# A change to a kernel

A Trainium2 kernel in raw Bass. Each change is traced through the code before it is run; then its result is given, and at the end why.

## The inputs

From the reference program:

~~~python
kernel_name = 'mk_xattn_ffn_d2_seqx_r8_a9daf9'
~~~

The reference program's inputs, by name, type and shape:

~~~text
x: float32 [4, 256, 256]
ctx_512: float32 [4, 256, 64]
L0_xattn_W: float32 [1, 128]
L0_xattn_b: float32 [1]
L0_ffn_gate_weight: float32 [8, 256]
L0_ffn_gate_up_weights: float32 [8, 352, 256]
L0_ffn_down_weights: float32 [8, 256, 176]
L0_ffn_shared_gate_up: float32 [704, 256]
L0_ffn_shared_down: float32 [256, 352]
L1_xattn_Wq: float32 [64, 64]
L1_xattn_Wk: float32 [64, 64]
L1_xattn_gamma_raw: float32 []
L1_ffn_gate_weight: float32 [64, 256]
L1_ffn_w_gate: float32 [64, 256, 96]
L1_ffn_w_up: float32 [64, 256, 96]
L1_ffn_w_down: float32 [64, 96, 256]
~~~

## The kernel

This version passes the check below. Parts that the changes do not touch are left out, as marked.

~~~python
from contextlib import ExitStack
import concourse.bass as bass
from concourse import mybir
F32 = mybir.dt.float32
F32R = mybir.dt.float32r
I32 = mybir.dt.int32
ALU = mybir.AluOpType
ACT = mybir.ActivationFunctionType
AX = mybir.AxisListType
P = 128
B, N, H = 4, 256, 256
D = 64
TILES = B * N // P
TPB = N // P
KH = H // P
# ... lines 16 to 23 left out
GU = KH * 2 * P
# ... lines 25 to 31 left out
E1, K1, F1 = 64, 8, 96
CAP = 192
SH = CAP // 2
MORE = -(-(B * N) // CAP)
BIG = float(1 << 20)
RANK_BITS = 10
RING = 4
# ... lines 39 to 44 stand in the diff
          [1, 0, 1, 0, 1, 1, 1, 1, 1, 0, 1, 1, 0, 1],
          [1, 0, 1, 0, 1, 1, 1, 1, 1, 0, 2, 1, 0, 0]]
LEARN_AT = [NCH - 1, NCH - 1, NCH - 1, NCH - 2]
assert all(sum(v) == ROUNDS8 for v in ROUNDS)
class Steps:
    def __init__(self, eng, sem, base=0):
        self.eng, self.sem, self.base, self.n = eng, sem, base, 0
    def add(self, ins):
        ins.then_inc(self.sem, 1)
        self.n += 1
    def wait(self):
        self.eng.wait_ge(self.sem, self.base + self.n)
    def link(self, *ins):
        for i in ins:
            self.add(i)
        self.wait()
def build(nc, ctxT_d, xp_d, small_d, qk_d, gu_d, dn_d, w1_d, wd_d, out):
    es = ExitStack()
    with es:
        def sb(name, shape, dt=F32, scope=es):
# ... lines 65 to 75 stand in the diff
        iota64 = sb("iota64", [P, E1])
        neg_half = sb("neg_half", [P, TILES])
        x1 = sb("x1", [P, TILES, H])
        small = sb("small", [P, KH * E0 + KH * E1 + 2])
        gate0T = small[:, 0:KH * E0].rearrange("p (k e) -> p k e", k=KH)
        gate1T = small[:, KH * E0:KH * (E0 + E1)].rearrange("p (k e) -> p k e", k=KH)
        gam0 = small[:, KH * (E0 + E1):KH * (E0 + E1) + 1]
        b_in = small[:, KH * (E0 + E1) + 1:KH * (E0 + E1) + 2]
# ... lines 84 to 90 left out
        ring = sb("ring", [P, RING * (4 * KH * F1 + 2 * H)])
        def two_kinds(name, shape):
            with ExitStack() as first:
                plain = sb(name, shape, F32, first)
            return plain, sb(name + "_r", shape, F32R)
        w_gu, w_lo = two_kinds("w_gu", [P, NCH, KH, 2, P])
        w_hi = sb("w_hi", [P, NCH, KH, 2, P], F32R)
        w_dn = sb("w_dn", [P, NCH, H])
# ... lines 99 to 114 left out
        combT = sb("combT", [P, B * N])
        sim = sb("sim", [P, TILES, N])
        sim_t = sb("sim_t", [P, TILES, N])
        simw = sb("simw", [P, TPB, N])
        v8 = sb("v8", [P, B, TPB, 8])
        AS = sb("AS", [P, 2 * TPB, N])
        A, S = AS[:, 0:TPB, :], AS[:, TPB:2 * TPB, :]
        silu = sb("silu", [P, BANKS, N])
        silu_c = sb("silu_c", [P, BANKS, N])
        hid = sb("hid", [P, HIDS, N])
        x2 = sb("x2", [P, TPB, H])
        st2 = sb("st2", [P, TPB, 6])
        mv2 = sb("mv2", [P, TPB, 2])
        sm = sb("sm", [P, 4, TPB])
        vt = sb("vt", [P, 2, TPB])
# ... lines 130 to 136 stand in the diff
        chosen = sb("chosen", [P, TPB, E1])
        chosen_sum = sb("chosen_sum", [P, E1])
        keyed = sb("keyed", [P, TPB, E1])
        top_key = sb("top_key", [P, TPB, K1])
        key_i = sb("key_i", [P, TPB, K1], I32)
        exp_i = sb("exp_i", [P, TPB, K1], I32)
        ovf = sb("ovf", [P, TPB, K1])
# ... lines 144 to 159 stand in the diff
        rank_all = sb("rank_all", [P, TILES, K1])
        exp_all = sb("exp_all", [P, TILES, K1])
# ... lines 162 to 167 left out
        clamp = sb("clamp", [P, TILES, K1])
# ... lines 169 to 172 left out
        level_hits = sb("level_hits", [1, RING, K1])
        level_count = sb("level_count", [1, RING])
        sends = sb("sends", [1, 2, RING], I32)
        level_row = sb("level_row", [1, K1], I32)
# ... lines 177 to 183 stand in the diff
                 for i in range(K1 - LATE)]
        cnt64 = sb("cnt64", [P, E1])
# ... lines 186 to 192 stand in the diff
        W2, X2 = 2 * 4 * KH * F1, 2 * KH * CAP
        w1_hi, w1_lo = [flat_hi[:, n * W2:(n + 1) * W2].rearrange("p (a f) -> p a f", a=2) for n in range(2)]
        xsT_hi, xsT_lo = [flat_hi[:, 2 * W2 + n * X2:2 * W2 + (n + 1) * X2]
                          .rearrange("p (n k s) -> p n k s", n=2, k=KH) for n in range(2)]
# ... lines 197 to 203 left out
        def comb_cols(b):
            if b in (0, 3):
                return bank[5][:, N:2 * N]
            return bank[6][:, (b - 1) * N:b * N]
        consts = sem("consts")
        ld_ctx = sem("ld_ctx")
        ld_x = [sem(f"ld_x{i}") for i in range(B)]
# ... lines 211 to 224 left out
        simt_ready = sem("simt_ready")
# ... lines 226 to 269 left out
        zeros_ready = sem("zeros_ready")
        zero_fill = sem("zero_fill")
# ... lines 272 to 278 stand in the diff
        w1_high = sem("w1_high")
        w1_ready = sem("w1_ready")
# ... lines 281 to 283 left out
        y1_done = sem("y1_done")
        ys_ready = sem("ys_ready")
# ... lines 286 to 288 left out
        chosen_counted = sem("chosen_counted")
        more_ready = sem("more_ready")
# ... lines 291 to 304 stand in the diff
        sent_more = sem("sent_more")
        block = es.enter_context(nc.Block())
# ... lines 307 to 312 left out
        def _(sp):
            def dma(dst, src, s):
                return sp.dma_start(dst, src).then_inc(s, 16)
            dma(ctxT[:, :], ctxT_d, ld_ctx)
            for b in range(B):
                dma(x1[:, b * TPB:(b + 1) * TPB, :].rearrange("p t h -> p (t h)"), xp_d[b], ld_x[b])
            for i, (c0, c1) in enumerate(GU_PARTS):
                dma(w_gu[:, c0:c1, :, :, :].rearrange("p c k g f -> p c (k g f)"),
                    gu_d[c0:c1].rearrange("c p f -> p c f"), ld_gu[i])
                if i == 0:
                    dma(w_dn[:, :, :].rearrange("p c h -> p (c h)"), dn_d, ld_dn)
            def load_weights(p, a):
                dma(w1_pair(a), w1_d[bass.ds(p, 1)].rearrange("a q f -> (a q) f"), ld_w1[a])
                dma(wd_sb[:, a, :, :].rearrange("p n h -> p (n h)"),
                    wd_d[bass.ds(p, 1)].rearrange("a f h -> (a f) h"), ld_w1[a])
            sp.wait_ge(zeros_ready, 2)
            for a in range(FILLS):
# ... lines 330 to 347 stand in the diff
                        load_rows(a, a)
                if isinstance(r, int):
                    for p in range(E1 // 2 - RING):
# ... lines 351 to 375 stand in the diff
                need = [sp.value_load(sends[0:1, n, a:a + 1], min_val=SENT_LEVEL, max_val=SENT_LEVEL * K1 // 2)
                        for n in range(2)]
                for n in range(2):
                    sp.wait_ge(sent_last[n], need[n])
                load_rows(a, a)
# ... lines 381 to 386 stand in the diff
            again = sp.value_load(more[0:1, 0:1], min_val=0, max_val=1)
            with sp.If(again):
                with sp.Fori(1, MORE) as r:
                    sp.wait_ge(y1_done, r * E1)
                    for a in range(RING):
# ... lines 392 to 397 stand in the diff
        def _(pool):
# ... lines 399 to 402 left out
            pool.iota(iota64[:, :], pattern=[[1, E1]], base=0, channel_multiplier=0,
                      allow_small_or_imprecise_dtypes=True).then_inc(consts, 1)
            pool.memset(ones[:, :], 1.0).then_inc(consts, 1)
            pool.wait_ge(pool_steps, 4)
            pool.affine_select(out=ident[:, :], in_=ident[:, :], compare_op=ALU.not_equal, fill=1.0, base=0,
                               pattern=[[-1, P]], channel_multiplier=1).then_inc(consts, 1)
# ... lines 409 to 415 stand in the diff
            def scaled(g):
                b, c = divmod(g, NCH)
                pool.wait_ge(silu_ready, g + 1)
                pool.tensor_tensor(silu_c[:, g % BANKS, :], silu[:, g % BANKS, :], combT[:, b * N:(b + 1) * N],
# ... lines 420 to 426 stand in the diff
                    scatter(q * TPB + n // K1, n % K1, sent)
# ... lines 428 to 443 left out
            done = 0
# ... lines 445 to 450 stand in the diff
                            pool.wait_ge(combT_ready, 1)
# ... lines 452 to 456 left out
                    if b > 0 and c in (1, 4):
# ... lines 458 to 463 stand in the diff
                    elif b > 1 and done < TPB * K1 and c < 13:
# ... lines 465 to 472 left out
            q = B - 1
# ... lines 474 to 477 left out
            pool.wait_ge(slot_ready, B)
            for lv in range(K1):
                if lv >= 2:
                    pool.wait_ge(sent_last[lv % 2], lv // 2 * SENT_LEVEL)
                for t in range(TPB):
                    scatter(q * TPB + t, K1 - 1 - lv, sent_last[lv % 2])
# ... lines 484 to 523 stand in the diff
                with pool.Fori(1, MORE) as r:
                    with pool.Fori(0, TILES) as j:
                        pool.sem_clear(idled)
                        pool.wait_ge(staged, 2 * ((r - 1) * TILES + j + 1))
# ... lines 528 to 536 stand in the diff
            pe.wait_ge(ld_ctx, 16)
# ... lines 538 to 549 left out
            def similarity(b):
# ... lines 551 to 553 left out
                if b == 3:
                    pe.wait_ge(simt_ready, 2)
                for t in range(TPB):
                    j = b * TPB + t
                    i = pe.matmul(sim_bank[b][:, t * N:(t + 1) * N], qT[:, j * P:(j + 1) * P],
                                  kT[:, b * N:(b + 1) * N], start=True, stop=True)
                i.then_inc(sim_done, 1)
            def turn_xn(b):
                pe.wait_ge(xn_ready, TPB * (b + 1))
                if b == 1:
                    pe.wait_ge(simt_ready, B)
# ... lines 565 to 653 left out
            for g in range(B * NCH):
# ... lines 655 to 658 left out
                if b == 0:
                    if c == 2:
                        pe.wait_ge(combx_ready, 1)
                        turn_comb(0)
                        pe.wait_ge(simt_ready, 1)
# ... lines 664 to 692 left out
            down(B * NCH - 3)
            down(B * NCH - 2)
            turn_A(B - 1)
            down(B * NCH - 1)
            turn_xn3(B - 1)
            logits1(B - 1)
            ranks(B - 1)
# ... lines 700 to 707 left out
            def turn_rows(r, i, u):
                a, n = u // 2 % RING, u % 2
                if n == 0:
                    pe.wait_ge(ld_xs[a], (r * NI + i + u // UN + 1) * 16)
                if not (isinstance(r, int) and isinstance(i, int) and r == 0 and i == 0 and u < 2):
                    pe.wait_ge(xsT_ready, r * E1 + i * UN + u - 1)
# ... lines 714 to 720 stand in the diff
                a, n = u // 2, u % 2
                if n == 0:
                    pe.wait_ge(w1_ready, r * (E1 // 2) + i * RING + a + 1)
                if warm:
                    pe.wait_ge(hid1_ready, r * E1 + i * UN + u - 1)
                pe.wait_ge(xsT_ready, r * E1 + i * UN + u + 1)
                for g in range(2):
                    o = bank[n][0:F1, g * CAP:(g + 1) * CAP]
                    for k in range(KH):
                        c = ((n * 2 + g) * KH + k) * F1
# ... lines 731 to 733 left out
                        ins = pe.matmul(o, low, xsT_hi[:, n, k, :], start=False, stop=(k == KH - 1))
                ins.then_inc(gu1_done, 1)
            def down1(r, i, u, warm):
                a, n = u // 2 % RING, u % 2
                pe.wait_ge(hid1_ready, r * E1 + i * UN + u + 1)
                if warm:
                    pe.wait_ge(ys_ready, r * E1 + i * UN + u - 1)
                for h in range(2):
                    ins = pe.matmul(bank[2 + n][0:SH, h * H:(h + 1) * H], hid1[:, n, h * SH:(h + 1) * SH],
                                    wd_sb[:, a, n, :], start=True, stop=True)
                ins.then_inc(y1_done, 1)
# ... lines 745 to 775 left out
            again = pe.value_load(more[0:1, 0:1], min_val=0, max_val=1)
# ... lines 777 to 780 left out
        def _(act):
            def dma(dst, src, s):
                return act.dma_start(dst, src).then_inc(s, 16)
# ... lines 784 to 794 left out
            def take_sim(b):
# ... lines 796 to 798 left out
                act.activation(dst[1], sim_bank[b][:, :], ACT.Tanh, scale=0.5 * SIM_SCALE).then_inc(simt_ready, 1)
# ... lines 800 to 813 left out
            def scale_simt(b):
                act.wait_ge(gam_ready, 1)
                act.wait_ge(simt_ready, B)
# ... lines 817 to 838 left out
            def keep_comb(b0, b1):
                n0, n1 = comb_cols(b0), comb_cols(b1)
                act.wait_ge(comb_tr, b1 + 1)
                if b0 == b1:
                    act.copy(combT[:, b0 * N:(b0 + 1) * N], n0).then_inc(combT_ready, 1)
                else:
                    act.copy(combT[:, b0 * N:(b1 + 1) * N], bank[6][:, :]).then_inc(combT_ready, 1)
# ... lines 846 to 863 left out
            for g in range(B * NCH):
# ... lines 865 to 867 left out
                act.activation(silu[0:m, g % BANKS, :], gu_bank[g % BANKS][0:m, 0:N], ACT.Silu).then_inc(silu_ready, 1)
# ... lines 869 to 907 left out
            affine2(B - 1, (1,))
            normal3(B - 1, (1,))
            keep_xn3T(B - 1)
            keep_logits(B - 1)
            act.wait_ge(wexp_in, 1)
            act.activation(lg_all[:, :, :], lg_all[:, :, :], ACT.Exp).then_inc(wexp_ready, 1)
            def gate(r, i, u):
                n = u % 2
                act.wait_ge(gu1_done, r * E1 + i * UN + u + 1)
                act.activation(silu1[:, n, :], bank[n][0:F1, 0:CAP], ACT.Silu).then_inc(silu1_ready, 1)
# ... lines 918 to 924 stand in the diff
            def rows_high(r, i, u):
                n = u % 2
                act.wait_ge(xs_tr, r * E1 + i * UN + u + 1)
                act.copy(xsT_hi[:, n, :, :].rearrange("p k s -> p (k s)"), bank[6 + n][:, 0:KH * CAP])\
                   .then_inc(xsT_high, 1)
            def weights_high(r, i, a):
                act.wait_ge(ld_w1[a % RING], (r * NI + i + a // RING + 1) * 32)
                act.copy(w1_hi[:, a % 2, :], w1_pair(a % RING)).then_inc(w1_high, 1)
            def step(r, i, u, last=False):
                gate(r, i, u)
                if u % 2 == 0 and (u < UN - 2 or not last):
                    weights_high(r, i, u // 2 + 1)
                if not (u == 0 and isinstance(i, int) and i == 0):
                    take(r, i, u - 1)
                if u < UN - 2 or not last:
                    rows_high(r, i, u + 2)
            def experts(r):
# ... lines 942 to 944 left out
                if isinstance(r, int):
# ... lines 946 to 959 left out
            again = act.value_load(more[0:1, 0:1], min_val=0, max_val=1)
# ... lines 961 to 964 left out
        def _(dve):
# ... lines 966 to 1004 left out
            def route_in(n, j0, j1):
# ... lines 1006 to 1009 left out
                dve.tensor_tensor(pr0[:, j0:j1, :], lg0[:, j0:j1, :],
                                  top0[:, j0:j1, 0:1].to_broadcast([P, j1 - j0, E0]), ALU.subtract).then_inc(pr0_in, 1)
# ... lines 1012 to 1014 left out
            def route_out(n, j0, j1):
# ... lines 1016 to 1021 left out
                dve.tensor_copy(comb_x[:, j0:j1, :, :].rearrange("p t e q -> p (t e) q"),
                                eq0[:, j0:j1, :].rearrange("p t e -> p (t e)").unsqueeze(2)
                                .to_broadcast([P, (j1 - j0) * E0, Q0])).then_inc(combx_ready, 1)
# ... lines 1025 to 1035 left out
            def learned(b):
                if b == 0:
                    dve.wait_ge(simt_scaled, B)
# ... lines 1039 to 1076 left out
            def find_slots(q):
                now = slice(q * TPB, (q + 1) * TPB)
# ... lines 1079 to 1083 left out
                s.link(dve.tensor_scalar(exp_i[:, :, :], key_i[:, :, :], RANK_BITS, None, ALU.logical_shift_right))
                s.link(dve.scalar_tensor_tensor(out=rank_all[:, now, :], in0=exp_i[:, :, :],
                                                scalar=-float(1 << RANK_BITS), in1=key_i[:, :, :],
                                                op0=ALU.mult, op1=ALU.add),
# ... lines 1088 to 1094 stand in the diff
                for t in range(TPB):
                    s.link(dve.tensor_tensor(chosen_sum[:, :], chosen_sum[:, :], chosen[:, t, :], ALU.add))
            def plan_slots(s):
                s.link(dve.tensor_scalar(valid[:, :, :], rank_all[:, :, :], float(CAP), None, ALU.is_lt),
# ... lines 1099 to 1106 stand in the diff
            dve.wait_ge(ld_small, 16)
            s.link(dve.tensor_scalar(b_half[:, :], b_in, 0.5, None, ALU.mult))
# ... lines 1109 to 1123 left out
            for b in range(2, B):
# ... lines 1125 to 1212 left out
            dve.tensor_reduce(level_max[:, :], level_bank[0:2 * K1, P:2 * P], AX.X, ALU.max).then_inc(level_max_ready, 1)
# ... lines 1214 to 1216 left out
            s.link(*[dve.scalar_tensor_tensor(out=level_hits[:, a, :], in0=level_bank[0:1, 2 * P + K1:2 * P + 2 * K1],
                                              scalar=-float(2 * a + 1), in1=ones[0:1, 0:K1], op0=ALU.is_ge,
                                              op1=ALU.mult, accum_out=level_count[:, a:a + 1])
                     for a in range(RING)])
            s.link(*[dve.tensor_scalar(sends[:, n, :], level_count[:, :], float(1 - n), None, ALU.add)
# ... lines 1222 to 1224 left out
            for n in range(2):
                dve.tensor_scalar(sends[:, n, :], sends[:, n, :], float(SENT_LEVEL), float(SENT_LEVEL),
                                  ALU.mult, ALU.max).then_inc(sends_ready, 1)
            dve.wait_ge(count_done, 1)
            s.link(dve.scalar_tensor_tensor(out=cnt64[:, :], in0=iota64[:, :], scalar=-float(1 << RANK_BITS),
                                            in1=bank[4][:, 0:E1], op0=ALU.mult, op1=ALU.add))
            s.link(dve.tensor_reduce(cnt[:, :], cnt64[:, :], AX.X, ALU.max))
            dve.tensor_scalar(more[:, :], cnt[:, :], float(CAP + 1), None, ALU.is_gt).then_inc(more_ready, 1)
            s.link(dve.tensor_copy(max_all[:, :], top_all[:, :, 0]))
            dve.tensor_tensor(lg_all[:, :, :], lg_all[:, :, :], max_all[:, :].unsqueeze(2).to_broadcast([P, TILES, E1]),
                              ALU.subtract).then_inc(wexp_in, 1)
            plan_slots(s)
            s.link(dve.tensor_copy(level_row[:, :], level_bank[0:1, 2 * P:2 * P + K1]))
# ... lines 1238 to 1246 stand in the diff
                dve.wait_ge(xsT_high, r * E1 + i * UN + u + 1)
                high, low = [v[:, n, :, :].rearrange("p k s -> p (k s)") for v in (xsT_hi, xsT_lo)]
                dve.tensor_tensor(low, bank[6 + n][:, 0:KH * CAP], high.bitcast(F32), ALU.subtract)\
                   .then_inc(xsT_ready, 1)
            def weights_low(r, i, a):
# ... lines 1252 to 1257 stand in the diff
                dve.tensor_tensor(hid1[:, n, :], silu1[:, n, :], bank[n][0:F1, CAP:2 * CAP], ALU.mult)\
                   .then_inc(hid1_ready, 1)
            def pick(s, j, u):
                if u == 0:
                    s.link(dve.tensor_scalar(exp_j[:, :, :], exp_all[:, bass.ds(j, 1), :], 1.0, None, ALU.mult),
                           dve.tensor_scalar(lg_j[:, :, :], lg_all[:, bass.ds(j, 1), :], 1.0, None, ALU.mult))
                elif u < UN - 1:
                    ks = range(0, 2) if u == 1 else range(u, u + 1)
                    for k in ks:
                        s.add(dve.scalar_tensor_tensor(out=junk[:, k, :], in0=iota64[:, :],
# ... lines 1268 to 1271 left out
                else:
                    s.link(dve.scalar_tensor_tensor(out=junk[:, u, :], in0=iota64[:, :],
                                                    scalar=exp_j[:, 0, u:u + 1], in1=lg_j[:, 0, :],
                                                    op0=ALU.is_equal, op1=ALU.mult, accum_out=top_j[:, 0, u:u + 1]))
                    s.link(dve.tensor_scalar(top_all[:, bass.ds(j, 1), :], top_j[:, :, :], 1.0, None, ALU.mult))
            def experts(r):
                first = isinstance(r, int)
# ... lines 1279 to 1281 left out
                if first:
                    dve.wait_ge(wexp_ready, 1)
                    ps = Steps(dve, pick_steps)
                    for v in range(E1):
                        i, u = divmod(v, UN)
                        hidden1(r, i, u)
                        if v < E1 - 2:
# ... lines 1289 to 1294 stand in the diff
                    for u in range(UN):
# ... lines 1296 to 1304 stand in the diff
                        rows_low(r, NI - 1, u + 2)
            def combine(r):
                dve.sem_clear(acc_steps)
                steps = Steps(dve, acc_steps)
# ... lines 1309 to 1318 stand in the diff
                        if last:
# ... lines 1320 to 1324 left out
            dve.sem_clear(acc_steps)
            ws = Steps(dve, acc_steps)
            ws.link(dve.tensor_reduce(wsum[:, :], top_all[:, :, :], AX.X, ALU.add))
            ws.link(dve.reciprocal(wsum[:, :], wsum[:, :]))
            ws.link(dve.tensor_tensor(top_all[:, :, :], top_all[:, :, :],
                                      wsum[:, :].unsqueeze(2).to_broadcast([P, TILES, K1]), ALU.mult))
# ... lines 1331 to 1333 left out
            again = dve.value_load(more[0:1, 0:1], min_val=0, max_val=1)
            with dve.If(again):
                with dve.Fori(1, MORE) as r:
                    dve.wait_ge(out_done, r * 16 * TILES)
                    dve.memset(cnt[:, :], 0.0)
                    dve.sem_clear(plan_steps)
                    s2 = Steps(dve, plan_steps)
                    s2.link(dve.tensor_scalar(rank_all[:, :, :], rank_all[:, :, :], -float(CAP), None, ALU.add))
                    plan_slots(s2)
                    s2.link(dve.tensor_tensor(w_now[:, :, :], valid[:, :, :], top_all[:, :, :], ALU.mult))
                    s2.link(dve.tensor_scalar(ovf_all[:, :, :], valid[:, :, :], -BIG, BIG, ALU.mult, ALU.add),
                            dve.scalar_tensor_tensor(out=slf_all[:, :, :], in0=exp_all[:, :, :], scalar=float(CAP),
                                                     in1=clamp[:, :, :], op0=ALU.mult, op1=ALU.add))
                    s2.link(dve.tensor_tensor(slf_all[:, :, :], slf_all[:, :, :], ovf_all[:, :, :], ALU.add))
                    with dve.Fori(0, TILES) as j:
                        for n in range(2):
# ... lines 1350 to 1356 stand in the diff
                    experts(r)
                    combine(r)
_INS = ['ctx', 'x', 'small', 'qk', 'gate_up0', 'down0', 'gate_up1', 'down1']
def kernel(**inputs):
# ... lines 1361 to 1366 left out
    def turned(gate):
        return gate.T.reshape(KH, P, -1).transpose(1, 0, 2).reshape(P, -1)
    def column(a):
        return _np.broadcast_to(a.reshape(1, 1), (P, 1))
    small = _np.concatenate([turned(v['L0_ffn_gate_weight']), turned(v['L1_ffn_gate_weight']),
                             column(v['L1_xattn_gamma_raw']), column(v['L0_xattn_b'])], axis=1)
    W = v['L0_xattn_W']
    qk = _np.concatenate([v['L1_xattn_Wq'].T, v['L1_xattn_Wk'].T, W[:, :D].T,
                          _np.broadcast_to(W[:, D:].T, (D, P))], axis=1)
    shared = _np.zeros((2, NSH * P, H), f32)
    shared[:, :FS] = v['L0_ffn_shared_gate_up'].reshape(2, FS, H)
    routed = v['L0_ffn_gate_up_weights'].reshape(E0, 2, Q0, RJ, H).transpose(1, 3, 0, 2, 4).reshape(2, RJ * P, H)
# ... lines 1379 to 1400 left out
~~~

## The check

Each version is built for the chip and then run in the instruction-level simulator with its race detector on. The run must end, and the outputs must be finite and agree with the reference within bounds. A version can fail by a data race, a semaphore race, a deadlock, NaN or inf, wrong values, a read of memory that it has not written, or a refusal by the build. The simulator fills memory that was never written with NaN and refuses most reads of bytes that still belong to an earlier tile. The race detector takes semaphore waits and drains, with what follows from them, as order. Queue order serves between TensorE's matmuls and transposes, except in the row-tile case below; on another engine it does not order a compute instruction's write after an earlier compute instruction's read, whatever the distance. It also counts as data races, when nothing orders them, two engines on one PSUM bank and 32-partition quadrant, reads included; two matmuls from different row tiles of one tiling mode into one bank and quadrant; and two Pool instructions in which different Q7 cores both read or both write the same 16 partitions, the cores being counted from each operand's start partition. A wait on an engine's compute instruction covers its earlier compute instructions. Most reads of SBUF or PSUM bytes last written under another tensor's name are refused, padding included.

## Change 1, to the kernel above

~~~diff
--- before.py
+++ after.py
@@ -39,6 +39,8 @@
 UN = 2 * RING
 NI = E1 // UN
 SENT_LEVEL = 16 * TPB
+HX = H + K1 + 1
+PAIRS = E1 // 2
 LOWEST = -3.0e38
 ROUNDS = [[0, 0, 1, 1, 1, 1, 1, 1, 1, 1, 0, 0, 1, 1],
           [1, 0, 1, 0, 1, 1, 1, 1, 1, 0, 1, 1, 0, 1],
@@ -65,11 +67,11 @@
             return scope.enter_context(nc.sbuf_tensor(name, shape, dt))
         def sem(name):
             return es.enter_context(nc.semaphore(name))
-        xs_dram = nc.dram_tensor("slots_in", [E1 * CAP, H], F32, kind="Internal").ap()
+        xs_dram = nc.dram_tensor("slots_in", [E1 * CAP, HX], F32, kind="Internal").ap()
         fill = xs_dram.rearrange("(a p q) h -> a p (q h)", p=P, q=8)
         FILLS = fill.shape[0]
-        ys_dram = nc.dram_tensor("slots_out", [E1 * CAP, H], F32, kind="Internal").ap()
-        fill_out = ys_dram.rearrange("(a p q) h -> a p (q h)", p=P, q=8)
+        z_dram = nc.dram_tensor("levels_out", [K1 * B * N, H], F32, kind="Internal").ap()
+        z_level = z_dram.rearrange("(a p q) h -> a p (q h)", a=K1, p=P)
         ident = sb("ident", [P, P])
         ones = sb("ones", [P, P])
         before = sb("before", [P, P])
@@ -130,7 +132,8 @@
         x3 = sb("x3", [P, TILES, H])
         adj = x3
         xnT = x3[:, :, :].rearrange("p (b k) n -> p b k n", k=KH)
-        xn3_all = sb("xn3_all", [P, TILES, H])
+        rows3 = sb("rows3", [P, TILES, HX])
+        xn3_all = rows3[:, :, 0:H]
         xn3T = sb("xn3T", [P, KH, N])
         lg_all = sb("lg_all", [P, TILES, E1])
         lgr = sb("lgr", [P, TPB, E1])
@@ -144,16 +147,21 @@
         slf = sb("slf", [P, TPB, K1])
         slot = sb("slot", [P, TILES, K1], I32)
         junk = comb_x[:, :, :, :].rearrange("p t e q -> p (t e q)").rearrange("p (n e) -> p n e", e=E1)
-        gath5 = sb("gath5", [P, TILES, H])
-        zeros = gath5[:, :, :].rearrange("p t h -> p (t h)")
+        zeros = sb("zeros", [P, 8 * HX])[:, :]
+        gath5 = zeros[:, 0:TILES * H].rearrange("p (t h) -> p t h", t=TILES)
         flat_ring = ring[:, :]
         W1, WD = RING * 4 * KH * F1, RING * 2 * H
         def w1_pair(a):
             return flat_ring[:, a * W1 // RING:(a + 1) * W1 // RING]
         wd_sb = flat_ring[0:F1, W1:W1 + WD].rearrange("p (a n h) -> p a n h", a=RING, n=2)
         flat_gu = w_gu[:, :, :, :, :].rearrange("p c k g f -> p (c k g f)")
-        xs_sb = flat_gu[0:SH, 0:RING * 4 * H].rearrange("p (a n s h) -> p a n s h", a=RING, n=2, s=2)
-        ys_sb = flat_gu[0:SH, RING * 4 * H:(RING + 2) * 4 * H].rearrange("p (a n s h) -> p a n s h", a=2, n=2, s=2)
+        XS = RING * 4 * HX
+        xs_sb = flat_gu[0:SH, 0:XS].rearrange("p (a n s h) -> p a n s h", a=RING, n=2, s=2)
+        ys_sb = flat_gu[0:SH, XS:XS + 8 * H].rearrange("p (a n s h) -> p a n s h", a=2, n=2, s=2)
+        below = sb("below", [SH, 2, 2, K1])
+        level = sb("level", [SH, 2, 2])
+        z_row = sb("z_row", [SH, RING, 2, 2], I32)
+        stage = sb("stage", [P, 1, HX])
         flat_dn = w_dn[:, :, :].rearrange("p c h -> p (c h)")
         silu1 = flat_dn[0:F1, 4 * CAP:6 * CAP].rearrange("p (n s) -> p n s", n=2)
         hid1 = flat_dn[0:F1, 6 * CAP:8 * CAP].rearrange("p (n s) -> p n s", n=2)
@@ -177,7 +185,6 @@
         stores = sb("stores", [1, 2, K1], I32)
         slf_all = sb("slf_all", [P, TILES, K1])
         ovf_all = sb("ovf_all", [P, TILES, K1])
-        gidx = sb("gidx", [P, TILES, K1], I32)
         gath = [x1, xn, gath2, sim, sim_t, gath5]
         LATE = len(gath)
         gath += [flat_ring[:, i * TILES * H:(i + 1) * TILES * H].rearrange("p (t h) -> p t h", t=TILES)
@@ -186,7 +193,7 @@
         cnt = sb("cnt", [P, 1])
         idle = sb("idle", [P, 1])
         more = sb("more", [P, 1], I32)
-        flat_xn3 = xn3_all[:, :, :].rearrange("p t h -> p (t h)")
+        flat_xn3 = rows3[:, :, :].rearrange("p t h -> p (t h)")
         ctxT, qT = flat_xn3[0:D, 0:B * N], flat_xn3[0:D, B * N:2 * B * N]
         kT = AS[0:D, :, :].rearrange("p t n -> p (t n)")
         flat_hi = w_hi[:, :, :, :, :].rearrange("p c k g f -> p (c k g f)")
@@ -272,7 +279,10 @@
         zero_fill_out = sem("zero_fill_out")
         ld_w1 = [sem(f"ld_w1_{i}") for i in range(RING)]
         ld_xs = [sem(f"ld_xs_{i}") for i in range(RING)]
-        st_ys = [sem(f"st_ys_{i}") for i in range(2)]
+        st_z = [sem(f"st_z_{i}") for i in range(2)]
+        z_row_ready = sem("z_row_ready")
+        place_steps = sem("place_steps")
+        places_ready = sem("places_ready")
         xs_tr = sem("xs_tr")
         xsT_high = sem("xsT_high")
         xsT_ready = sem("xsT_ready")
@@ -291,14 +301,13 @@
         plan_steps = sem("plan_steps")
         acc_steps = sem("acc_steps")
         pick_steps = sem("pick_steps")
-        gidx_ready = sem("gidx_ready")
         levels_ready = sem("levels_ready")
         levels_tr = sem("levels_tr")
         level_max_ready = sem("level_max_ready")
         level_row_done = sem("level_row_done")
         stores_ready = sem("stores_ready")
-        gathered = [sem(f"gathered_{i}") for i in range(K1 - 1)]
-        gathered_last = [sem(f"gathered_last_{i}") for i in range(TILES)]
+        ld_z = [sem(f"ld_z_{i}") for i in range(K1 - 1)]
+        ld_z_last = [sem(f"ld_z_last_{i}") for i in range(4)]
         acc_done = sem("acc_done")
         staged = sem("staged")
         idled = sem("idled")
@@ -330,18 +339,14 @@
                 dma(fill[a], zeros, zero_fill)
             for a in range(RING):
                 load_weights(a, a)
-            for a in range(FILLS):
-                dma(fill_out[a], zeros, zero_fill_out)
+            for a in range(K1):
+                dma(z_level[a], zeros[:, 0:TILES * H], zero_fill_out)
             xs_pair = xs_dram.rearrange("(p n q s) h -> p q n (s h)", n=2, q=SH, s=2)
-            ys_pair = ys_dram.rearrange("(p n q s) h -> p q n (s h)", n=2, q=SH, s=2)
             out_tile = out.rearrange("b (t p) h -> (b t) p h", p=P)
             def one(v, p):
                 return v[bass.ds(p, 1)].rearrange("a q n f -> (a q) n f")
             def load_rows(p, a):
                 dma(xs_sb[:, a, :, :, :].rearrange("p n s h -> p n (s h)"), one(xs_pair, p), ld_xs[a])
-            def store_rows(r, p, a):
-                sp.wait_ge(ys_ready, r * E1 + 2 * p + 2)
-                dma(one(ys_pair, p), ys_sb[:, a % 2, :, :, :].rearrange("p n s h -> p n (s h)"), st_ys[a % 2])
             def experts(r):
                 if not isinstance(r, int):
                     for a in range(RING):
@@ -351,25 +356,41 @@
                         sp.wait_ge(y1_done, 2 * p + 2)
                         load_rows(p + RING, p % RING)
                         load_weights(p + RING, p % RING)
-                        store_rows(r, p, p % RING)
-                    for a in range(RING):
-                        store_rows(r, E1 // 2 - RING + a, a)
                     return
                 with sp.Fori(0, NI - 1) as i:
                     for a in range(RING):
                         sp.wait_ge(y1_done, r * E1 + UN * i + 2 * a + 2)
                         load_rows(RING * (i + 1) + a, a)
                         load_weights(RING * (i + 1) + a, a)
-                        store_rows(r, RING * i + a, a)
-                for a in range(RING):
-                    store_rows(r, E1 // 2 - RING + a, a)
+            def load_level(lv, lands):
+                to = gath[lv][:, :, :].rearrange("p t h -> p (t h)")
+                if lv < K1 - 1:
+                    dma(to, z_level[lv], lands[lv])
+                else:
+                    part = TILES * H // 4
+                    for n in range(4):
+                        dma(to[:, n * part:(n + 1) * part], z_level[lv][:, n * part:(n + 1) * part], ld_z_last[n])
+            def load_levels():
+                sp.wait_ge(stores_ready, 2)
+                for lv in range(K1):
+                    need = [sp.value_load(stores[0:1, n, K1 - 1 - lv:K1 - lv], min_val=64, max_val=64 * (PAIRS // 2))
+                            for n in range(2)]
+                    for n in range(2):
+                        sp.wait_ge(st_z[n], need[n])
+                    if lv == LATE:
+                        sp.wait_ge(y1_done, E1)
+                    load_level(lv, ld_z)
+            def load_levels_again(r):
+                for n in range(2):
+                    sp.wait_ge(st_z[n], (r + 1) * 64 * (PAIRS // 2))
+                for lv in range(K1):
+                    load_level(lv, ld_z)
             def results(r):
                 with sp.Fori(0, TILES) as j:
                     sp.wait_ge(acc_done, r * TILES + j + 1)
                     dma(out_tile[bass.ds(j, 1)].rearrange("a p h -> (a p) h"),
                         x3[:, bass.ds(j, 1), :].rearrange("p a h -> p (a h)"), out_done)
             sp.wait_ge(hid_ready, B * NCH)
-            sp.wait_ge(zero_fill_out, 16 * FILLS)
             sp.wait_ge(sent, 16 * (TILES - TPB) * K1)
             sp.wait_ge(sends_ready, 2)
             for a in range(RING):
@@ -381,6 +402,7 @@
             for n in range(2):
                 sp.wait_ge(sent_last[n], SENT_LEVEL * K1 // 2)
             experts(0)
+            load_levels()
             results(0)
             sp.wait_ge(out_done, 16 * TILES)
             sp.wait_ge(more_ready, 1)
@@ -392,6 +414,7 @@
                         load_weights(a, a)
                     sp.wait_ge(sent_more, r * 16 * TILES * K1)
                     experts(r)
+                    load_levels_again(r)
                     results(r)
                 sp.wait_ge(out_done, MORE * 16 * TILES)
         @block.gpsimd
@@ -409,7 +432,7 @@
             pool.affine_select(out=before[:, :], in_=before[:, :], compare_op=ALU.is_gt, fill=0.0, base=0,
                                pattern=[[1, P]], channel_multiplier=-1).then_inc(consts, 1)
             for h in range(2):
-                pool.memset(zeros[:, h * 1024:(h + 1) * 1024], 0.0).then_inc(zeros_ready, 1)
+                pool.memset(zeros[:, h * 4 * HX:(h + 1) * 4 * HX], 0.0).then_inc(zeros_ready, 1)
             def rsqrt(i, dst, src):
                 pool.wait_ge(var_ready, i + 1)
                 pool.tensor_tensor(dst, src, neg_half[:, 0:src.shape[1]], ALU.pow).then_inc(rsq_ready, 1)
@@ -420,7 +443,7 @@
                                    ALU.mult).then_inc(scaled_ready, 1)
             def scatter(j, k, signal):
                 pool.indirect_dma_start(xs_dram, bass.IndirectOffsetOnAxis(ap=slot[:, j, k:k + 1], axis=0),
-                                        xn3_all[:, j, :], None, bounds_check=E1 * CAP - 1,
+                                        rows3[:, j, :], None, bounds_check=E1 * CAP - 1,
                                         oob_is_err=False).then_inc(signal, 16)
             def send(q, n0, n1):
                 for n in range(n0, n1):
@@ -445,6 +468,9 @@
             for b in range(B):
                 if b == 1:
                     pool.wait_ge(zero_fill, 16 * FILLS)
+                    pool.wait_ge(simt_ready, B)
+                    pool.iota(rows3[:, :, HX - 1:HX].rearrange("p t a -> p (t a)"), pattern=[[1, TILES]], base=0,
+                              channel_multiplier=TILES, allow_small_or_imprecise_dtypes=True).then_inc(places_ready, 1)
                 for c in range(NCH):
                     if c >= NSH:
                         if b == 0 and c == NSH:
@@ -458,6 +484,7 @@
                         rsqrt(4 + 2 * (b - 1) + (c == 4), sm[:, 0, :], vt[:, c // 4, :])
                     if b > 0 and c == 13:
                         pool.wait_ge(slot_ready, b)
+                        pool.wait_ge(places_ready, 1)
                     if b > 1 and c < NSH:
                         send(b - 2, done, done + 2)
                         done += 2
@@ -484,40 +511,24 @@
             def idle_step():
                 pool.tensor_tensor(idle[:, :], idle[:, :], idle[:, :], ALU.add).then_inc(idled, 1)
                 pool.wait_ge(idled, 1)
-            def gather_level(r, lv):
-                if lv == LATE:
+            def until(s, n, again):
+                if again:
                     pool.sem_clear(idled)
-                    pool.wait_ge(y1_done, (r + 1) * E1)
+                pool.wait_ge(s, n)
+                if again:
                     idle_step()
-                for j in range(TILES):
-                    pool.indirect_dma_start(gath[lv][:, j, :], None, ys_dram,
-                                            bass.IndirectOffsetOnAxis(ap=gidx[:, j, K1 - 1 - lv:K1 - lv], axis=0))\
-                        .then_inc(gathered[lv] if lv < K1 - 1 else gathered_last[j], 16)
-            def gather_early():
-                pool.wait_ge(gidx_ready, 1)
-                pool.wait_ge(stores_ready, 2)
-                need = [[pool.value_load(stores[0:1, a, k:k + 1], min_val=16, max_val=16 * (E1 // 4))
-                         for a in range(2)] for k in range(K1)]
-                for lv in range(K1):
-                    for a in range(2):
-                        if lv < K1 - 1:
-                            pool.sem_clear(idled)
-                            pool.wait_ge(st_ys[a], need[K1 - 1 - lv][a])
-                            idle_step()
-                        else:
-                            pool.wait_ge(st_ys[a], 16 * (E1 // 4))
-                    gather_level(0, lv)
-            def gather(r):
-                for a in range(2):
-                    pool.sem_clear(idled)
-                    pool.wait_ge(st_ys[a], (r + 1) * 16 * (E1 // 4))
-                    idle_step()
-                pool.sem_clear(idled)
-                pool.wait_ge(gidx_ready, r + 1)
-                idle_step()
-                for lv in range(K1):
-                    gather_level(r, lv)
-            gather_early()
+            def scatter_pair(r, i, a):
+                again = not isinstance(r, int)
+                until(z_row_ready, r * PAIRS + i * RING + a + 1, again)
+                for n in range(2):
+                    until(ys_ready, r * E1 + i * UN + 2 * a + n + 1, again)
+                    for h in range(2):
+                        pool.indirect_dma_start(z_dram, bass.IndirectOffsetOnAxis(ap=z_row[:, a, n, h:h + 1], axis=0),
+                                                ys_sb[:, a % 2, n, h, :], None, bounds_check=K1 * B * N - 1,
+                                                oob_is_err=False).then_inc(st_z[a % 2], 16)
+            pool.wait_ge(zero_fill_out, 16 * K1)
+            for p in range(PAIRS):
+                scatter_pair(0, p // RING, p % RING)
             pool.wait_ge(more_ready, 1)
             again = pool.value_load(more[0:1, 0:1], min_val=0, max_val=1)
             with pool.If(again):
@@ -528,9 +539,11 @@
                         idle_step()
                         for k in range(K1):
                             pool.indirect_dma_start(xs_dram, bass.IndirectOffsetOnAxis(ap=slot[:, 0, k:k + 1], axis=0),
-                                                    x2[:, 0, :], None, bounds_check=E1 * CAP - 1,
+                                                    stage[:, 0, :], None, bounds_check=E1 * CAP - 1,
                                                     oob_is_err=False).then_inc(sent_more, 16)
-                    gather(r)
+                    with pool.Fori(0, NI) as i:
+                        for a in range(RING):
+                            scatter_pair(r, i, a)
         @block.tensor
         def _(pe):
             pe.wait_ge(ld_qk, 16)
@@ -714,7 +727,7 @@
                 for k in range(KH):
                     for h in range(2):
                         ins = pe.transpose(bank[6 + n][:, k * CAP + h * SH:k * CAP + (h + 1) * SH],
-                                           xs_sb[:, a, n, h, :].rearrange("p (q k) -> p k q", k=KH)[:, k, :],
+                                           xs_sb[:, a, n, h, 0:H].rearrange("p (q k) -> p k q", k=KH)[:, k, :],
                                            ident[0:SH, 0:SH])
                 ins.then_inc(xs_tr, 1)
             def gate_up1(r, i, u, warm):
@@ -918,7 +931,7 @@
             def take(r, i, u):
                 a, n = u // 2 % 2, u % 2
                 if n == 0 and not (isinstance(i, int) and isinstance(r, int) and i == 0 and u < 4):
-                    act.wait_ge(st_ys[a], (r * (E1 // 4) + i * (RING // 2) + u // 4) * 16)
+                    act.wait_ge(st_z[a], (r * (PAIRS // 2) + i * (RING // 2) + u // 4) * 64)
                 act.wait_ge(y1_done, r * E1 + i * UN + u + 1)
                 act.copy(ys_sb[:, a, n, :, :].rearrange("p s h -> p (s h)"), bank[2 + n][0:SH, :])\
                    .then_inc(ys_ready, 1)
@@ -1088,7 +1101,8 @@
                        dve.scalar_tensor_tensor(out=slf[:, :, :], in0=exp_i[:, :, :],
                                                 scalar=float(CAP - (1 << RANK_BITS)), in1=key_i[:, :, :],
                                                 op0=ALU.mult, op1=ALU.add))
-                s.link(dve.tensor_scalar(ovf[:, :, :], rank_all[:, now, :], float(CAP), BIG, ALU.is_ge, ALU.mult))
+                s.link(dve.tensor_scalar(ovf[:, :, :], rank_all[:, now, :], float(CAP), BIG, ALU.is_ge, ALU.mult),
+                       dve.tensor_scalar(rows3[:, now, H:H + K1], exp_i[:, :, :], 1.0, None, ALU.add))
                 dve.tensor_tensor(slot[:, now, :], slf[:, :, :], ovf[:, :, :], ALU.add).then_inc(slot_ready, 1)
                 s.link(dve.tensor_copy(exp_all[:, now, :], exp_i[:, :, :]))
             def count_chosen():
@@ -1099,8 +1113,6 @@
                        dve.tensor_scalar(clamp[:, :, :], rank_all[:, :, :], 0.0, float(CAP - 1), ALU.max, ALU.min))
                 s.link(dve.scalar_tensor_tensor(out=valid[:, :, :], in0=rank_all[:, :, :], scalar=0.0,
                                                 in1=valid[:, :, :], op0=ALU.is_ge, op1=ALU.mult))
-                dve.scalar_tensor_tensor(out=gidx[:, :, :], in0=exp_all[:, :, :], scalar=float(CAP),
-                                         in1=clamp[:, :, :], op0=ALU.mult, op1=ALU.add).then_inc(gidx_ready, 1)
             dve.wait_ge(consts, 1)
             s.link(dve.tensor_scalar(chosen_sum[:, :], iota64[:, :], float((1 << RANK_BITS) // P), 1.0 / P,
                                      ALU.mult, ALU.add))
@@ -1238,9 +1250,9 @@
             s.link(dve.tensor_scalar(stores[:, 1, :], level_row[:, :], 2, None, ALU.add))
             s.link(dve.tensor_scalar(stores[:, 0, :], level_row[:, :], 2, None, ALU.logical_shift_right),
                    dve.tensor_scalar(stores[:, 1, :], stores[:, 1, :], 2, None, ALU.logical_shift_right))
-            dve.tensor_scalar(stores[:, 0, :], stores[:, 0, :], 16.0, 16.0, ALU.mult, ALU.add)\
+            dve.tensor_scalar(stores[:, 0, :], stores[:, 0, :], 64.0, 64.0, ALU.mult, ALU.add)\
                .then_inc(stores_ready, 1)
-            dve.tensor_scalar(stores[:, 1, :], stores[:, 1, :], 16.0, 16.0, ALU.mult, ALU.max)\
+            dve.tensor_scalar(stores[:, 1, :], stores[:, 1, :], 64.0, 64.0, ALU.mult, ALU.max)\
                .then_inc(stores_ready, 1)
             def rows_low(r, i, u):
                 n = u % 2
@@ -1252,6 +1264,23 @@
                 dve.wait_ge(w1_high, r * (E1 // 2) + i * RING + a + 1)
                 dve.tensor_tensor(w1_lo[:, a % 2, :], w1_pair(a % RING), w1_hi[:, a % 2, :].bitcast(F32),
                                   ALU.subtract).then_inc(w1_ready, 1)
+            def place_rows(r, i, a):
+                first = isinstance(r, int) and isinstance(i, int)
+                if not first:
+                    dve.sem_clear(place_steps)
+                dve.wait_ge(ld_xs[a], (r * NI + i + 1) * 16)
+                if not (first and i == 0):
+                    dve.wait_ge(st_z[a % 2], (r * (PAIRS // 2) + i * (RING // 2) + a // 2 - 1) * 64)
+                s = Steps(dve, place_steps)
+                if first:
+                    s.base = 2 * (i * RING + a)
+                now = iota64[0:SH, bass.ds(i * UN + 2 * a, 2)]
+                s.link(dve.tensor_tensor(below[:, :, :, :], xs_sb[:, a, :, :, H:H + K1],
+                                         now.unsqueeze(2).unsqueeze(3).to_broadcast([SH, 2, 2, K1]), ALU.is_le))
+                s.link(dve.tensor_reduce(level[:, :, :], below[:, :, :, :], AX.X, ALU.add))
+                dve.scalar_tensor_tensor(out=z_row[:, a, :, :], in0=level[:, :, :], scalar=float(B * N),
+                                         in1=xs_sb[:, a, :, :, HX - 1], op0=ALU.mult, op1=ALU.add)\
+                   .then_inc(z_row_ready, 1)
             def hidden1(r, i, u):
                 n = u % 2
                 dve.wait_ge(silu1_ready, r * E1 + i * UN + u + 1)
@@ -1289,6 +1318,8 @@
                             if u % 2 == 0:
                                 weights_low(r, i, u // 2 + 1)
                             rows_low(r, i, u + 2)
+                        if u % 2 == 0:
+                            place_rows(r, i, u // 2)
                         pick(ps, i, u)
                     return
                 with dve.Fori(0, NI - 1) as i:
@@ -1296,9 +1327,12 @@
                         hidden1(r, i, u)
                         if u % 2 == 0:
                             weights_low(r, i, u // 2 + 1)
+                            place_rows(r, i, u // 2)
                         rows_low(r, i, u + 2)
                 for u in range(UN):
                     hidden1(r, NI - 1, u)
+                    if u % 2 == 0:
+                        place_rows(r, NI - 1, u // 2)
                     if u < UN - 2:
                         if u % 2 == 0:
                             weights_low(r, NI - 1, u // 2 + 1)
@@ -1309,10 +1343,10 @@
                 for lv in range(K1):
                     last = lv == K1 - 1
                     if not last:
-                        dve.wait_ge(gathered[lv], (r + 1) * 16 * TILES)
+                        dve.wait_ge(ld_z[lv], (r + 1) * 16)
                     for j in range(TILES):
                         if last:
-                            dve.wait_ge(gathered_last[j], (r + 1) * 16)
+                            dve.wait_ge(ld_z_last[j // 2], (r + 1) * 16)
                         ins = dve.scalar_tensor_tensor(out=x3[:, j, :], in0=gath[lv][:, j, :],
                                                        scalar=w_now[:, j, K1 - 1 - lv:K1 - lv], in1=x3[:, j, :],
                                                        op0=ALU.mult, op1=ALU.add)
@@ -1350,7 +1384,7 @@
                             dve.wait_ge(sent_last[n], SENT_LEVEL * K1 // 2)
                         dve.tensor_scalar(slot[:, 0:1, :], slf_all[:, bass.ds(j, 1), :], 1.0, None, ALU.mult)\
                            .then_inc(staged, 1)
-                        dve.tensor_scalar(x2[:, 0:1, :], xn3_all[:, bass.ds(j, 1), :], 1.0, None, ALU.mult)\
+                        dve.tensor_scalar(stage[:, :, :], rows3[:, bass.ds(j, 1), :], 1.0, None, ALU.mult)\
                            .then_inc(staged, 1)
                         dve.wait_ge(sent_more, ((r - 1) * TILES + j + 1) * 16 * K1)
                         dve.memset(cnt[:, :], 0.0)
~~~

### Trace

1. Hunks in order.
 - Constants HX = 256+8+1 = 265 and PAIRS = 32.
 - xs_dram rows widen to HX. ys_dram gives way to z_dram [8192, 256], viewed as z_level.
 - rows3 [P,8,265] holds xn3_all in columns 0:256.
 - zeros becomes its own tensor, with gath5 inside it. xs_sb and ys_sb are re-laid in flat_gu. below, level, z_row and stage are new, gidx goes.
 - ctxT and qT are re-based on rows3.
 - Semaphores: st_z, z_row_ready, place_steps, places_ready, ld_z and ld_z_last come; st_ys, gidx_ready and gathered* go.
 - SP: z zero fills, no row stores, load_levels, one wait dropped.
 - Pool: memset sizes, iota, wider scatter, scatter_pair in place of the gathers.
 - PE: transpose slice. ACT: take waits on st_z.
 - DVE: expert columns, stores times 64, place_rows, combine waits, stage.

2. Shapes. xs_dram has 64*192 = 12288 rows; fill has 12 pieces of 8*265 = 2120 columns, the width of zeros. The memset halves are 0:1060 and 1060:2120. z_level[a] is [128, 8*256], matched by `zeros[:, 0:TILES * H]`. XS = 4*4*265 = 4240, plus 2048 is 6288, within flat_gu's 14*512 = 7168. Semaphore names fall by two. SBUF grows by 288+288+1060+128+16+64-256 = 1588 bytes per partition; the total cannot be formed.

3. Does the scatter index match the load? The iota writes 8p+t, and z_level row a*1024+8p+q lands in tile q. Level counts experts with exp+1 <= e, hence those below e. Keys come in descending order, as the weight column K1-1-lv assumes, so an expert with m lower ones sits at K1-1-m. The indices agree. For the row's own expert, e+1 <= e is false, so the level is at most 7.

4. What do empty slots do? Their nine extra columns are zero, so level = 8 and the index is 8192. `bounds_check=K1 * B * N - 1` is 8191 with `oob_is_err=False`: dropped. Valid indices are unique, since one token and level name one expert, so the DMA page's repeated-index warning does not bite. In later rounds stale xs rows rewrite their own token and level with the same value, and w_now masks them. Unwritten z rows hold zeros.

5. Is z filled before scatters? Pool has `wait_ge(zero_fill_out, 16 * K1)`, eight fills of 16. SP's dropped wait guarded stores that are gone. gath5 overwrites zeros only after st_z, which follows both of Pool's fill waits.

6. Does the iota damage qT? Tile t's column is at 265t+264, inside ctxT or qT for the lower tiles. Pool first takes `wait_ge(simt_ready, B)`; the fourth take_sim follows the fourth similarity on PE, so both operands are spent. Could that wait hang? turn_xn(1) on PE waits for the same count, and b=1 gates need its result, so the count does not rest on Pool's b=1 work. take_sim's own wait is left out. The scatters read the column after `wait_ge(places_ready, 1)` at b=1, c=13, before the first send.

7. Expert columns: `rows3[:, now, H:H + K1]` is written in a link that waits, before the slot_ready instruction. Scatters wait slot_ready. Tiles of different q are disjoint. An int32 expert number (at most 63) plus 1.0 is exact in fp32.

8. place_rows operands. xs_sb gives [96,2,2,8], and iota64 sliced by two broadcasts over two zero-step dimensions: three free dimensions, all SBUF, all from partition 0. The reduce runs over X. z_row is int32, and level*1024+token stays exact below 2^24.

9. place_steps by hand: pair 0 base 0, waits 1 and 2; pair 1 base 2, waits 3 and 4; pair 31 base 62, waits 63 and 64. Later rounds clear first, after all earlier increments were awaited. Is level overwritten while the previous z_row instruction reads it? The next link writes below and waits; that wait covers the earlier z_row instruction before the reduce writes level.

10. z_row reuse: at i=1, a=0 the wait is (2-1)*64 = 64, so pair 0 is done. At a=2 it is 128, pair 2 done. At i=7, a=3 it is (14+1-1)*64 = 896, fourteen odd pairs, through pair 27. At r=1, i=0, a=0 it is 15*64, through pair 28. Each is the last user of its slot.

11. Can SP reload xs_sb[a] under DVE's read? `wait_ge(y1_done, ... 2 * a + 2)` needs down1 of u=2a+1, which needs hid1_ready from hidden1(2a+1). place_rows(a) runs at u=2a, earlier on DVE. The wait covers it in all three loop forms.

12. st_z counts. Each pair makes four DMAs of 16. Could pair 2 help satisfy the 64 meant for pair 0? `take` for u=4 waits st_z[0] >= 64 before writing ys_sb, and Pool's pair 2 waits ys_ready 5. Hence the pairs on one semaphore are serial, and a multiple of 64 has one meaning. The same wait protects ys_sb. At round 1, u=0 it waits 16*64, the whole previous round.

13. Progress: pair p needs z_row from place_rows at u=2p and ys from take at u=2p and 2p+1. DVE at pair p waits only pair p-4, ACT only p-2. No cycle. Pool enters after the last sends, which PE's input loads wait on anyway.

14. Early level loads: for greatest expert x, even pairs needed are (x>>2)+1 and odd ones (x+2)>>2, times 64, up to 1024, matching min and max. Later scatters write only higher levels, so z_level[lv] is disjoint from them. Completion is by full DMA counts.

15. Gather targets. Levels 0 to 5 overwrite x1, xn, gath2, sim, sim_t and gath5, after stores_ready (DVE), and st_z (Pool, and ACT through ys_ready). Levels 6 and 7 overlay ring columns 0:4096; `sp.wait_ge(y1_done, E1)` puts them after every weight read by ACT, DVE and PE. The last level's four pieces of 512 columns are two tiles each, matching `ld_z_last[j // 2]`. Later rounds load after st_z of the full round, following the previous combine.

16. More rounds: stage is written while no DMA reads it, since DVE waits sent_more for each j. Pool's `until` clears idled after its own earlier wait, and idle_step repeats an existing idiom. z is rewritten only after z_row_ready of round r, which follows the combine that awaited ld_z. SP now loads sixteen more values; the Trainium skill does not say how many registers remain. The iota view merges a size-one inner dimension, which describes a plain stride of 265.

17. Weighing: no printed line opens a race, cycle or wrong index. The riskiest access is SP's early read of z_level while Pool scatters on; it is closed by the st_z wait on the per-level count, together with ACT's 64-step waits. Remaining doubt lies in space, registers and the iota view at build. The forecast is a pass.

Verdict before the run: it passes the check (chance of passing: 80 in 100).

### Result

The version passed the check. It also gave the right result on a Trainium2 chip.

## Why change 1 passed

A near version read memory that it had not written, or went out of bounds:

~~~text
RuntimeError: Attempt to read data for sbuf tensor zeros (id: 67) accessed memory that's partially uninitialized
~~~

From that version to this one:

~~~diff
--- before.py
+++ after.py
@@ -433,5 +433,5 @@
                                pattern=[[1, P]], channel_multiplier=-1).then_inc(consts, 1)
             for h in range(2):
-                pool.memset(zeros[:, h * 1024:(h + 1) * 1024], 0.0).then_inc(zeros_ready, 1)
+                pool.memset(zeros[:, h * 4 * HX:(h + 1) * 4 * HX], 0.0).then_inc(zeros_ready, 1)
             def rsqrt(i, dst, src):
                 pool.wait_ge(var_ready, i + 1)
@@ -512,8 +512,15 @@
                 pool.tensor_tensor(idle[:, :], idle[:, :], idle[:, :], ALU.add).then_inc(idled, 1)
                 pool.wait_ge(idled, 1)
+            def until(s, n, again):
+                if again:
+                    pool.sem_clear(idled)
+                pool.wait_ge(s, n)
+                if again:
+                    idle_step()
             def scatter_pair(r, i, a):
-                pool.wait_ge(z_row_ready, r * PAIRS + i * RING + a + 1)
+                again = not isinstance(r, int)
+                until(z_row_ready, r * PAIRS + i * RING + a + 1, again)
                 for n in range(2):
-                    pool.wait_ge(ys_ready, r * E1 + i * UN + 2 * a + n + 1)
+                    until(ys_ready, r * E1 + i * UN + 2 * a + n + 1, again)
                     for h in range(2):
                         pool.indirect_dma_start(z_dram, bass.IndirectOffsetOnAxis(ap=z_row[:, a, n, h:h + 1], axis=0),
@@ -1259,6 +1266,8 @@
                                   ALU.subtract).then_inc(w1_ready, 1)
             def place_rows(r, i, a):
+                first = isinstance(r, int) and isinstance(i, int)
+                if not first:
+                    dve.sem_clear(place_steps)
                 dve.wait_ge(ld_xs[a], (r * NI + i + 1) * 16)
-                first = isinstance(r, int) and isinstance(i, int)
                 if not (first and i == 0):
                     dve.wait_ge(st_z[a % 2], (r * (PAIRS // 2) + i * (RING // 2) + a // 2 - 1) * 64)
@@ -1266,6 +1275,4 @@
                 if first:
                     s.base = 2 * (i * RING + a)
-                else:
-                    dve.sem_clear(place_steps)
                 now = iota64[0:SH, bass.ds(i * UN + 2 * a, 2)]
                 s.link(dve.tensor_tensor(below[:, :, :, :], xs_sb[:, a, :, :, H:H + K1],
~~~

The easiest break is the width of the zero source. Widening rows to `HX` = 265 makes each `fill[a]` piece 128 x 8*265 = 2120 columns, and `zeros` is now its own tensor of that width. SP sends all of it with `dma(fill[a], zeros, zero_fill)` after two `zeros_ready` increments. The rule comes from the check: a version can fail by a read of memory that it has not written. In this version `pool.memset(zeros[:, h * 4 * HX:(h + 1) * 4 * HX], 0.0)` writes 0:1060 and 1060:2120, so every column is covered.

The near version kept halves of 1024. They covered 0:2048 and left 72 columns unwritten, although both increments arrived. Its message names tensor `zeros` as partially uninitialized, which fits that read. The message does not name the instruction, so `fill[a]` is the likely reader: the other source, `zeros[:, 0:TILES * H]`, stays inside 0:2048. The zeros also carry meaning: the extra columns of an empty slot give level 8 and index 8192, which the bound 8191 drops.

The near version also differed in `until` and in where `place_steps` is cleared. Its message says nothing of those, and their separate effect is not run. In this version early loads of `z_level` are held by the per-level `st_z` waits, and `take` keeps each multiple of 64 unambiguous.

The trace in hindsight. The forecast was right. Step 2 decided the near version's risk: it set the 2120 columns of `fill` beside "0:1060 and 1060:2120". Steps 10, 12 and 14 close the reuse and count risks; 64, 128, 896 and 15*64 recount correctly, as do 1588 bytes and two fewer semaphore names. Step 6 rested partly on left-out lines of `take_sim`, as it admits, and of the PE code. The clean build settles the doubts on space, registers and the iota view. The chip gave the right result too; that is one run's result and proves no ordering.

To carry over. When a row is widened and a staging buffer becomes its own tensor, recount the literal bounds of the memset that fills it against the full width every DMA reads. A semaphore count shows that the memsets ran, not that they cover the buffer.
